# A change to a kernel

A Trainium2 kernel in raw Bass for eight cores. Each change is traced through the code before it is run; then its result is given, and at the end why.

## The inputs

From the reference program:

~~~python
kernel_name = 'mk_perceiver_d2_seqx_r8_d35dc0'
~~~

The reference program's inputs, by name, type and shape, before any split over the cores:

~~~text
x: float32 [4, 128, 128]
ctx_1024: float32 [4, 2048, 128]
mask_BxS2_bf1: bool [4, 2048]
L0_xattn_ln_x_g: float32 [128]
L0_xattn_ln_x_b: float32 [128]
L0_xattn_ln_l_g: float32 [128]
L0_xattn_ln_l_b: float32 [128]
L0_xattn_qn_g: float32 [64]
L0_xattn_kn_g: float32 [64]
L0_xattn_Wq: float32 [128, 1024]
L0_xattn_Wkv: float32 [128, 2048]
L0_xattn_Wout: float32 [1024, 128]
L0_xattn_bout: float32 [128]
L0_attn_Wq: float32 [128, 1024]
L0_attn_bq: float32 [1024]
L0_attn_Wk: float32 [128, 1024]
L0_attn_bk: float32 [1024]
L0_attn_Wv: float32 [128, 1024]
L0_attn_bv: float32 [1024]
L0_attn_Wo: float32 [1024, 128]
L0_attn_bo: float32 [128]
L0_attn_W1: float32 [128, 512]
L0_attn_b1: float32 [512]
L0_attn_W2: float32 [512, 128]
L0_attn_b2: float32 [128]
L0_attn_g1: float32 [128]
L0_attn_be1: float32 [128]
L0_attn_g2: float32 [128]
L0_attn_be2: float32 [128]
L0_ffn_Wqkv: float32 [6, 128, 3072]
L0_ffn_q_scale: float32 [6, 64]
L0_ffn_k_scale: float32 [6, 64]
L0_ffn_Wo: float32 [6, 1024, 128]
L0_ffn_ln_g: float32 [6, 128]
L0_ffn_ln_b: float32 [6, 128]
L0_ffn_W1: float32 [6, 128, 682]
L0_ffn_b1: float32 [6, 682]
L0_ffn_W2: float32 [6, 341, 128]
L0_ffn_b2: float32 [6, 128]
L1_xattn_Wq_c: float32 [128, 128]
L1_xattn_bq_c: float32 [128]
L1_xattn_Wk_s: float32 [128, 128]
L1_xattn_bk_s: float32 [128]
L1_xattn_Wv_s: float32 [128, 128]
L1_xattn_bv_s: float32 [128]
L1_xattn_Wq_s: float32 [128, 128]
L1_xattn_bq_s: float32 [128]
L1_xattn_Wk_c: float32 [128, 128]
L1_xattn_bk_c: float32 [128]
L1_xattn_Wv_c: float32 [128, 128]
L1_xattn_bv_c: float32 [128]
L1_xattn_Wg: float32 [128, 256]
L1_xattn_bg: float32 [128]
L1_attn_Wq: float32 [128, 128]
L1_attn_Wk: float32 [128, 128]
L1_attn_Wv: float32 [128, 128]
L1_attn_Wc: float32 [128, 128]
L1_attn_Ltri: float32 [16, 8, 8]
L1_ffn_router_w: float32 [8, 128]
L1_ffn_router_bias: float32 [8]
L1_ffn_sw1: float32 [128, 256]
L1_ffn_sw3: float32 [128, 256]
L1_ffn_sw2: float32 [256, 128]
L1_ffn_ew1: float32 [8, 128, 128]
L1_ffn_ew2: float32 [8, 128, 128]
~~~

## The kernel

This version passes the check below. Parts that the changes do not touch are left out, as marked.

~~~python
from contextlib import ExitStack
import concourse.bass as bass
import numpy as np
from concourse import mybir
from concourse.alu_op_type import AluOpType as ALU
F32 = mybir.dt.float32
BF16 = mybir.dt.bfloat16
F16 = mybir.dt.float16
U8 = mybir.dt.uint8
U32 = mybir.dt.uint32
ACT = mybir.ActivationFunctionType
AX = mybir.AxisListType
P = 128
CORES = 8
BATCHES = 4
B = 1
N = B * P
D = 128
H = 16
DH = 64
INNER = H * DH
PAIRS = INNER // P
CTX = 2048
CT = CTX // P
BANK = 512
# ... lines 26 to 28 left out
        self.eng, self.sem, self.done = eng, sem, 0
    def link(self, ins):
        ins.then_inc(self.sem, 1)
        self.done += 1
        self.eng.wait_ge(self.sem, self.done)
# ... lines 34 to 41 left out
def row(ap, n=P):
    return ap.rearrange("(a d) -> a d", a=1).partition_broadcast(n).rearrange("p a d -> p (a d)")
# ... lines 44 to 46 left out
    def sb(self, name, shape, dt=F32):
        return self.ctx.enter_context(self.nc.sbuf_tensor(f"{self.name}_{name}", shape, dt))
    def ps(self, name, shape, dt=F32):
        return self.ctx.enter_context(self.nc.psum_tensor(f"{self.name}_{name}", shape, dt))
    def sem(self, name):
        return self.nc.alloc_semaphore(f"{self.name}_{name}")
class Norm:
    def __init__(self, s, tiles, mhalf, name="ln"):
        self.nc, self.tiles, self.mhalf = s.nc, tiles, mhalf
# ... lines 56 to 58 left out
    def vector(self, eng, own, src, dst, count, part=None):
        nc = self.nc
        first, end = part or (0, self.tiles)
# ... lines 62 to 67 left out
        nc.vector.tensor_scalar(self.var[:, first:end], self.mv[:, first:end, 1], 1e-5, None, ALU.add).then_inc(self.var_ready, 1)
        eng.wait_ge(self.rstd_ready, count)
        for t in range(first, end):
# ... lines 71 to 73 left out
    def pool(self, eng, count, part=None):
        first, end = part or (0, self.tiles)
        eng.wait_ge(self.var_ready, count)
        self.nc.gpsimd.tensor_tensor(self.rstd[:, first:end], self.var[:, first:end], self.mhalf[:, 0:end - first], ALU.pow).then_inc(self.rstd_ready, 1)
class LinearWeights:
    NF = 4
    ROWS = ("bo", "g1", "be1", "b2", "g2", "be2")
    def __init__(self, s):
# ... lines 82 to 90 stand in the diff
        for w, n in ((self.o, "Wo"), (self.ff2, "W2")):
# ... lines 92 to 97 stand in the diff
    LOADS, CONSTANTS = 8, 3
    def __init__(self, s):
        self.qkv, self.o = s.sb("lt_w_qkv", [P, 2, 3 * INNER]), s.sb("lt_w_o", [P, 2, PAIRS, D])
# ... lines 101 to 104 left out
        self.loaded = [s.sem("lt_loaded0"), s.sem("lt_loaded1")]
    def total(self, layer):
# ... lines 107 to 111 left out
    def load(self, sp, io, layer):
# ... lines 113 to 116 left out
        sp.dma_start(self.qkv[:, u, :], of("Wqkv")).then_inc(self.loaded[u], 16)
        sp.dma_start(self.gains[:, u].rearrange("p a n -> p (a n)"), row(of("gains"))).then_inc(self.loaded[u], 16)
        sp.dma_start(self.cols[:, u, :], of("cols")).then_inc(self.loaded[u], 16)
        sp.dma_start(self.o[:, u, :, :], of("Wo").rearrange("(c p) n -> p c n", p=P)).then_inc(self.loaded[u], 16)
        sp.dma_start(self.ff1[:, u, :], of("W1")).then_inc(self.loaded[u], 16)
        sp.dma_start(self.ff2[:, u, 0:self.FT - 1, :], of("W2")[0:full, :].rearrange("(c p) n -> p c n", p=P)).then_inc(self.loaded[u], 16)
        sp.dma_start(self.ff2[0:self.FF - full, u, self.FT - 1, :], of("W2")[full:self.FF, :]).then_inc(self.loaded[u], 16)
        sp.dma_start(self.row_2[:, u, :], row(of("b2"))).then_inc(self.loaded[u], 16)
# ... lines 125 to 128 left out
        self.gate, self.cols, self.rows = s.sb("ta_w_g", [P, 2, D]), s.sb("ta_cols", [P, 2]), s.sb("ta_rows", [P, 3, D])
        self.causal = {n: s.sb("ca_" + n, [P, D]) for n in ("Wq", "Wk", "Wv", "Wc")}
        self.l_raw, self.l_mask = s.sb("ca_l_raw", [P, D // H]), s.sb("ca_l_mask", [P, D])
        self.before = s.sb("ca_before", [P, P])
# ... lines 133 to 135 left out
        self.loaded = s.sem("late_loaded")
        self.total = 16 * (4 + 1 + 2 + 3 + 4 + 3 + 8)
# ... lines 138 to 164 left out
        self.rows = s.sb("first_vectors", [self.COUNT, D])
        self.loaded = s.sem("vectors_loaded")
        self.total = 16 * (len(self.AFFINE) + 2 * len(self.GAINS))
# ... lines 168 to 178 left out
        self.w_k, self.w_q, self.cols = s.sb("ctx_w_k", [P, D]), s.sb("ctx_w_q", [P, D]), s.sb("ctx_cols", [P, 2])
        self.loaded = s.sem("ctx_w_loaded")
        self.total = 16 * 4
# ... lines 182 to 186 left out
def latent_cross_attention(nc, io, g):
    KT = CT + 1
# ... lines 189 to 191 left out
    RING = 3
    BEHIND = 2
    WARM = (24, 1, 2, 2, 0)
# ... lines 195 to 199 left out
    GROUPS = [range(a, min(a + 4, KT)) for a in range(0, KT, 4)]
    NG = len(GROUPS)
    UNITS = PAIRS * NG
    MAXIMA_AT = {0: (0, 1), 1: (2,), 2: (3, 4)}
    MAXIMA_FIRST = {0: (0,), 1: (1,), 2: (2,), 3: (3, 4)}
    OUT_AT, TOP_AT = NG - 2, NG - 1
    TABLE_AT, MASK_AT = 12, 3
    TERMS = 1 + 4
    with ExitStack() as ctx:
        s = Stage(nc, ctx, "xa")
        w_q = s.sb("w_q", [P, INNER])
        w_kv = s.sb("w_kv", [P, 2 * INNER])
        w_out = s.sb("w_out", [P, PAIRS, D])
        cols = s.sb("cols", [P, 8])
        rows = s.sb("rows", [P, 5, D])
        stat = s.sb("stat", [P, CT + 1, 6])
        mv = s.sb("mv", [P, CT + 1, 2])
        ve = s.sb("ve", [P, CT + 1])
        rstd = s.sb("rstd", [P, CT + 1])
        lat = s.sb("lat", [P, B, D])
        lat_T = s.sb("lat_T", [P, B, P])
        side = g["context"]
        ctx_raw = side.raw
# ... lines 223 to 229 stand in the diff
        keys = s.sb("keys", [P, KT, PAIRS, P])
# ... lines 231 to 261 stand in the diff
        vectors = g["vectors"]
        ctx_in = [s.sem(f"ctx_in{c}") for c in range(4)]
        w_q_in, w_k_in = s.sem("w_q_in"), s.sem("w_k_in")
        mask_in = s.sem("mask_in")
        dve_own, act_own, pool_own = s.sem("dve_own"), s.sem("act_own"), s.sem("pool_own")
        var_ready, rstd_ready = s.sem("var_ready"), s.sem("rstd_ready")
        z_ready, zT_ready, xnT_ready, xn_ready = s.sem("z_ready"), s.sem("zT_ready"), s.sem("xnT_ready"), s.sem("xn_ready")
# ... lines 269 to 273 left out
        over_ready, x_high, x_halved = s.sem("over_ready"), s.sem("x_high"), s.sem("x_halved")
        rough_ready, masked, shift_set, shift_ready, shift_turned, shiftT_ready, mask_in_rows, mask_set = (s.sem(n) for n in
            ("rough_ready", "masked", "shift_set", "shift_ready", "shift_turned", "shiftT_ready", "mask_in_rows", "mask_set"))
        sums_ready = s.sem("sums_ready")
        sim_ready, exp_ready, p_high, low_even, low_odd = (s.sem(n) for n in
            ("sim_ready", "exp_ready", "p_high", "low_even", "low_odd"))
        summed, rsum_ready, o_even, o_odd, o_turned, oT_ready, v_ready, att_ready = (s.sem(n) for n in
            ("summed", "rsum_ready", "o_even", "o_odd", "o_turned", "oT_ready", "v_ready", "att_ready"))
        latn_ready, latT_turned, latT_ready = s.sem("latn_ready"), s.sem("latT_turned"), s.sem("latT_ready")
        y_ready, x_ready = s.sem("y_ready"), s.sem("x_ready")
        mask_dram = io["mask_BxS2_bf1"]
        x_res, ident = g["x_res"], g["ident"]
        block = ctx.enter_context(nc.Block())
        def rough_banks(p, c):
            first = 2 * (c % 3) if p == 0 else 4
            return first, first + 1
        def sim_banks(u):
# ... lines 291 to 296 stand in the diff
            return 2 * (p * NG + c + 1)
        def context(b):
            return io["ctx_1024"][b].rearrange("a (p t) d -> (a p) t d", p=P)
        def mask(b):
            return mask_dram[b].partition_broadcast(P).rearrange("p a n -> p (a n)")
        @block.sync
        def _(sp):
            for c in range(4):
                tiles = slice(4 * c, 4 * c + 4)
# ... lines 306 to 312 stand in the diff
            side.load(sp, io)
            sp.wait_ge(pen_ready, 4)
            sp.wait_ge(shift_set, 3)
            for e in range(2):
                first = e * DH + 1
                for j in range(4):
                    sp.dma_start(mask_rows[first + j:first + j + 1, 0:4, :], pen[0:1, 0:CTX].rearrange("a (c j p) -> a j c p", c=4, j=4)[:, j]).then_inc(mask_in_rows, 16)
                sp.dma_start(mask_rows[first:first + 1, 4, :], pen[0:1, CTX:KEYS]).then_inc(mask_in_rows, 16)
# ... lines 321 to 324 left out
        def _(pool):
# ... lines 326 to 328 left out
            def affine_tokens(t):
                own.link(nc.gpsimd.tensor_tensor(xn[:, t, :], xn[:, t, :], own_rows[:, 0, :], ALU.mult))
                nc.gpsimd.tensor_tensor(xn[:, t, :], xn[:, t, :], own_rows[:, 1, :], ALU.add).then_inc(xn_ready, 1)
            nc.gpsimd.memset(pen[:, CTX:KEYS], 0.0)
            latent = slice(CT, CT + 1)
            for n, tiles in enumerate((latent, slice(0, 4), latent, slice(4, 8), slice(8, 12), slice(12, 16))):
                pool.wait_ge(var_ready, n + 1)
                power(rstd[:, tiles], ve[:, tiles], g["mhalf"][:, 0:tiles.stop - tiles.start]).then_inc(rstd_ready, 1)
            pool.wait_ge(affine_in, AFFINE_KEPT)
            nc.gpsimd.tensor_scalar(bounds[:, :, 0:D], rows[:, 0:4, :], 0.0, None, ALU.max)
            nc.gpsimd.tensor_scalar(bounds[:, :, D], cols[:, 0:4], 0.0, None, ALU.max)
            nc.gpsimd.tensor_scalar(below[:, :, 0:D], rows[:, 0:4, :], 0.0, None, ALU.min)
            own.link(nc.gpsimd.tensor_scalar(below[:, :, D], cols[:, 0:4], 0.0, None, ALU.min))
            own.link(nc.gpsimd.tensor_tensor(bounds[:], bounds[:], below[:], ALU.subtract))
            own.link(nc.gpsimd.tensor_tensor(bound[:], bounds[:, 0:2, :], bounds[:, 2:4, :], ALU.add))
            own.link(nc.gpsimd.tensor_scalar(bound[:, 0, :], bound[:, 0, :], NORM_MAX, None, ALU.mult))
            own.link(nc.gpsimd.tensor_tensor(bound[:, 1, :], bound[:, 0, :], bound[:, 1, :], ALU.add))
            nc.gpsimd.tensor_scalar(bound[:, 1, :], bound[:, 1, :], 2.0 ** -10, 1e-30, ALU.mult, ALU.add).then_inc(bound_ready, 1)
            nc.gpsimd.memset(shift[:], 0.0).then_inc(shift_set, 1)
            own.link(nc.gpsimd.tensor_tensor(tile_of[:], ident[:, 1:5], ident[:, DH + 1:DH + 5], ALU.add))
# ... lines 349 to 355 stand in the diff
                        k = (t - 1) % 2
                        pool.wait_ge(inv_ready, t)
# ... lines 358 to 361 left out
                    if t < NT:
                        pool.wait_ge(sums_ready, t + 1)
# ... lines 364 to 376 stand in the diff
                nc.gpsimd.tensor_tensor(x_halves[:, :, 1, 0:D], xn[:], x_halves[:, :, 0, 0:D], ALU.subtract).then_inc(x_halved, 1)
                for u in range(UNITS):
                    n = len(GROUPS[u % NG]) * P
                    pool.wait_ge(p_high, u + 1)
                    nc.gpsimd.tensor_tensor(p_T[:, u % RING, 1, 1, 0:n], prob[:, u % RING, 1, 0:n], p_T[:, u % RING, 0, 1, 0:n],
                                            ALU.subtract).then_inc(low_odd, 1)
        @block.tensor
        def _(pe):
            def project(b, t):
                if t >= LAG:
                    pe.wait_ge(kn_ready, b * NT + (t - LAG + 1))
                if t == 0:
                    pe.wait_ge(affine_in, AFFINE_KEPT)
# ... lines 390 to 413 left out
            def rough_score(p, c):
                tiles, n = slice(GROUPS[c][0], GROUPS[c][-1] + 1), len(GROUPS[c]) * P
# ... lines 416 to 434 left out
            def score(p, c):
                u = p * NG + c
                if c == 0:
                    pe.wait_ge(shiftT_ready, 2 * (p + 1))
                    if p == 0:
                        pe.wait_ge(mask_set, 1)
                        pe.wait_ge(masked, masked_until(0, NG - 1))
# ... lines 442 to 460 left out
            def gather(u):
                p, c = u // NG, u % NG
                if u == 0:
# ... lines 464 to 477 stand in the diff
                pe.wait_ge(o_even, p + 1)
                pe.wait_ge(o_odd, p + 1)
                if p + 2 < PAIRS:
                    pe.wait_ge(masked, masked_until(p + 2, NG - 1))
                for e in range(2):
                    mm = nc.tensor.transpose(bank[:, 5, e * P:(e + 1) * P], o[:, e, :], ident[:])
                mm.then_inc(o_turned, 1)
            def value(p):
                pe.wait_ge(oT_ready, p + 1)
                for e in range(2):
                    h = 2 * p + e
                    mm = nc.tensor.matmul(bank[half(e), 5, 2 * P:3 * P], w_kv[:, INNER + h * DH:INNER + (h + 1) * DH], o_T[:, e, :],
                                          start=True, stop=True)
                mm.then_inc(v_ready, 1)
            def put_out(pairs):
                pe.wait_ge(att_ready, pairs[-1] + 1)
# ... lines 494 to 497 left out
            def stay_warm(n, at=4):
                for _ in range(n):
                    nc.tensor.matmul(bank[:, at, 0:P], ident[:], ident[:], start=True, stop=True)
            pe.wait_ge(vectors.loaded, vectors.total)
# ... lines 502 to 554 left out
        def _(act):
# ... lines 556 to 567 left out
            def keep_turned(b, t):
                for h in range(2):
                    act.wait_ge(kn_turned, 2 * t + 1 + h)
                    four = slice(4 * h, 4 * h + 4)
                    if t == 0:
                        act.wait_ge(gain_ready, 1)
                        nc.scalar.activation(queries[:, four, :].rearrange("p c k -> p (c k)"), bank[:, 6 + h, :], ACT.Copy,
                                             scale=cols[:, 6:7]).then_inc(kept, 1)
                    else:
                        nc.scalar.copy(keys[:, t - 1, four, :].rearrange("p c k -> p (c k)"), bank[:, 6 + h, :]).then_inc(kept, 1)
            def keep_shift(p):
                act.wait_ge(shift_turned, p + 1)
                if p == 0:
                    act.wait_ge(shift_set, 2)
                for e in range(1 if p == 0 else 2):
                    top = slice(e * DH, e * DH + 1)
                    nc.scalar.copy(shift_T[top, p % 2, :, :], bank[top, 4, 0:P].unsqueeze(1).to_broadcast([1, 4, P])).then_inc(shiftT_ready, 1)
            def exponent(u):
                n = len(GROUPS[u % NG]) * P
                first = sim_banks(u)[0]
                act.wait_ge(sim_ready, u + 1)
                if u >= RING:
                    act.wait_ge(low_even, u - RING + 1)
                    act.wait_ge(low_odd, u - RING + 1)
                nc.scalar.activation(prob[:, u % RING, :, 0:n], bank[:, first:first + 2, 0:n], ACT.Exp, bias=exp_bias, scale=unit).then_inc(exp_ready, 1)
            def keep_prob(u):
                n = len(GROUPS[u % NG]) * P
                act.wait_ge(exp_ready, u + 1)
                if u >= RING:
                    act.wait_ge(summed, u - RING + 1)
# ... lines 598 to 604 stand in the diff
            preload(ACT.Sqrt)
# ... lines 606 to 612 stand in the diff
                                 bias=cols[:, 3:4], scale=cols[:, 2:3]).then_inc(latT_ready, 1)
            act.wait_ge(latT_ready, 1)
            nc.scalar.copy(xn_T[:, CTX:KEYS], lat_T[:, 0, :]).then_inc(xnT_ready, 1)
            def keep_context(c):
                act.wait_ge(zT_ready, c + 1)
                nc.scalar.activation(xn_T[:, c * BANK:(c + 1) * BANK], bank[:, 6 + c % 2, :], ACT.Identity,
                                     bias=cols[:, 1:2], scale=cols[:, 0:1]).then_inc(xnT_ready, 1)
            def batch(b):
# ... lines 621 to 629 left out
                act.wait_ge(xn_ready, CT + 1)
                act.wait_ge(proj_ready, NT)
                nc.scalar.copy(x_halves[:, :, 0, 0:D], xn[:]).then_inc(x_high, 1)
                keep_shift(0)
# ... lines 634 to 644 stand in the diff
                keep_out_turned(PAIRS - 1)
            for c in range(4):
                keep_context(c)
            batch(B - 1)
        @block.vector
        def _(dve):
            own = Chain(dve, dve_own)
            def statistics(src, tiles, at=0):
                for t in tiles:
                    last = nc.vector.bn_stats(stat[:, at + t, :], src[:, t, :])
                own.link(last)
                for t in tiles:
                    last = nc.vector.bn_aggr(mv[:, at + t, :], stat[:, at + t, :])
                own.link(last)
                every = slice(at + tiles[0], at + tiles[-1] + 1)
                nc.vector.tensor_scalar(ve[:, every], mv[:, every, 1], 1e-5, None, ALU.add).then_inc(var_ready, 1)
            def standardise(src, dst, tiles, rstd_count, signal=None, at=0):
# ... lines 662 to 672 left out
            def invert(b, t):
                dve.wait_ge(root_ready, b * NT + (t + 1))
                nc.vector.reciprocal(inv[:, t % 2, :], root[:, t % 2, :]).then_inc(inv_ready, 1)
# ... lines 676 to 682 left out
            def weigh_gains():
                dve.wait_ge(affine_in, AFFINE_KEPT)
# ... lines 685 to 695 left out
            def mask_part(p, c):
                lo, n = c * BANK, len(GROUPS[c]) * P
                dve.wait_ge(rough_ready, p * NG + c + 1)
                for e in range(2):
                    if p + c > 0:
                        dve.wait_ge(masked, masked_until(p, c) - 3 + e)
                    nc.vector.tensor_tensor_reduce(out=unused[:, e, 0:n], in0=bank[:, rough_banks(p, c)[e], 0:n], in1=pen[:, lo:lo + n], scale=1.0,
                                                   scalar=-3e38, op0=ALU.add, op1=ALU.max, accum_out=mx[:, e, c:c + 1]).then_inc(masked, 1)
            def row_max(p):
                dve.wait_ge(masked, masked_until(p, NG - 1))
                if p == 0:
                    dve.wait_ge(shift_set, 1)
# ... lines 708 to 710 left out
            def keep_low(u):
                n = len(GROUPS[u % NG]) * P
                dve.wait_ge(p_high, u + 1)
                nc.vector.tensor_tensor(p_T[:, u % RING, 1, 0, 0:n], prob[:, u % RING, 0, 0:n], p_T[:, u % RING, 0, 0, 0:n],
# ... lines 715 to 739 stand in the diff
                statistics(ctx_raw, range(4 * c, 4 * c + 4))
            def prepare(c, rstd_count):
                standardise(ctx_raw, z, range(4 * c, 4 * c + 4), rstd_count, signal=z_ready)
            def attention(b):
                for t in range(NT + LAG):
# ... lines 745 to 748 left out
                    if t == 2:
                        dve.wait_ge(mask_in, 16)
# ... lines 751 to 763 left out
                dve.wait_ge(shift_set, 2)
                nc.vector.tensor_copy(shift_T[DH:DH + 1, 0, :, :], bank[DH:DH + 1, 4, 0:P].unsqueeze(1).to_broadcast([1, 4, P])).then_inc(shiftT_ready, 1)
# ... lines 766 to 790 left out
            standardise(lat, lat_n, range(B), 3, at=CT).then_inc(latn_ready, 1)
# ... lines 792 to 801 left out
def linear_attention(nc, io, g):
    NF = 4
    WIDTH = DH + 1
    HALVES = 2
# ... lines 806 to 818 stand in the diff
        k_lin, k_neg, k_exp, k_phi = (s.sb(n, [P, INNER]) for n in ("k_lin", "k_neg", "k_exp", "k_phi"))
        v_one = s.sb("v_one", [P, PAIRS, 2, WIDTH])
        q_pos, q_neg, q_exp, q_phi = (s.sb(n, [P, PAIRS, P]) for n in ("q_pos", "q_neg", "q_exp", "q_phi"))
        kv = s.sb("kv", [P, PAIRS, 2, WIDTH])
        den, o_tok, o_T = s.sb("den", [P, H]), s.sb("o_tok", [P, INNER]), s.sb("o_T", [P, PAIRS, P])
        warm = s.sb("warm", [P, 1])
# ... lines 825 to 831 stand in the diff
            ("klin_ready", "v_ready", "kexp_ready", "kphi_ready", "qpos_ready", "qexp_ready", "qphi_ready"))
        kv_made, kv_first, kv_second, num_ready, o_ready, o_turned, oT_first, oT_second, wo_ready = (s.sem(n) for n in
            ("kv_made", "kv_first", "kv_second", "num_ready", "o_ready", "o_turned", "oT_first", "oT_second", "wo_ready"))
# ... lines 835 to 838 left out
        def part(i):
            return slice(i * BANK, (i + 1) * BANK)
        def sums(n, e):
            m = len(GROUPS[n])
            return bank[e * DH:(e + 1) * DH, SUM_BANK + n, 0:m * 2 * WIDTH].rearrange("p (c e n) -> p c e n", e=2, n=WIDTH)[:, :, e, :]
        def kept(n, e):
# ... lines 845 to 852 stand in the diff
        @block.gpsimd
        def _(pool):
# ... lines 855 to 861 left out
        def _(pe):
            def stay_warm(n):
                for _ in range(n):
                    nc.tensor.matmul(bank[:, WARM_BANK, 0:P], ident[:], ident[:], start=True, stop=True)
# ... lines 866 to 868 left out
            pe.wait_ge(w.loaded, w.total)
            pe.wait_ge(srcT_ready, 1)
            def project_value(i):
                nc.tensor.matmul(bank[:, V_BANK + i, :], src_T[:], w.v[:, part(i)], start=True, stop=True).then_inc(v_proj, 1)
# ... lines 873 to 877 left out
            def sum_up(n):
                pairs = GROUPS[n]
                pe.wait_ge(v_ready, 1 + pairs[-1] // PH)
# ... lines 881 to 888 left out
            project_query(0)
            pe.wait_ge(kexp_ready, HALVES)
# ... lines 891 to 903 stand in the diff
                pe.wait_ge(qphi_ready, 1 + pairs[-1] // PH)
                for j, p in enumerate(pairs):
# ... lines 906 to 908 left out
            for i in range(HALVES):
                for c in range(PH):
                    p = i * PH + c
                    if c == 0:
                        pe.wait_ge(o_ready, 2 + i)
                    mm = nc.tensor.transpose(bank[:, TURN_BANK + i, c * P:(c + 1) * P], o_tok[:, p * P:(p + 1) * P], ident[:])
                mm.then_inc(o_turned, 1)
            for p in range(PAIRS):
                if p % PH == 0:
# ... lines 918 to 924 stand in the diff
            for c in range(NF):
                nc.tensor.matmul(bank[:, F_BANK + c, 0:P], w.ff1[:, c * P:(c + 1) * P], x1_T[:], start=True, stop=True).then_inc(f_proj, 1)
            for c in range(NF):
# ... lines 928 to 934 stand in the diff
            nc.scalar.activation(warm[:], ident[:, 0:1], ACT.Exp)
            act.wait_ge(w.loaded, w.total)
            own.link(nc.scalar.mul(col_nq[:], w.col_q[:], -1.0))
            act.wait_ge(src_turned, 1)
            nc.scalar.copy(src_T[:], bank[:, K_BANK, 0:P]).then_inc(srcT_ready, 1)
            for i in range(HALVES):
                act.wait_ge(klin_ready, i + 1)
                own.link(nc.scalar.activation(k_neg[:, part(i)], k_lin[:, part(i)], ACT.Relu, scale=-1.0))
                nc.scalar.activation(k_exp[:, part(i)], k_neg[:, part(i)], ACT.Exp, scale=-1.0).then_inc(kexp_ready, 1)
            for i in range(HALVES):
# ... lines 945 to 955 left out
                nc.scalar.activation(q_exp[:, half, :], q_neg[:, half, :], ACT.Exp, scale=-1.0).then_inc(qexp_ready, 1)
            act.wait_ge(ones_ready, 1)
            for n in range(len(GROUPS)):
                act.wait_ge(kv_made, n + 1)
                nc.scalar.copy(kept(n, 1), sums(n, 1)).then_inc(kv_second, 1)
            nc.scalar.activation(warm[:], ident[:, 0:1], ACT.Gelu)
            act.wait_ge(o_turned, 1)
            nc.scalar.copy(o_T[:, 0:PH, :].rearrange("p c q -> p (c q)"), bank[:, TURN_BANK, :]).then_inc(oT_first, 1)
            act.wait_ge(x1_turned, 1)
            nc.scalar.copy(x1_T[:], bank[:, XT_BANK, 0:P]).then_inc(x1T_ready, 1)
# ... lines 966 to 969 left out
        def _(dve):
            own = Chain(dve, dve_own)
            norm.vector(dve, own, x_res, src, 1).then_inc(src_ready, 1)
            dve.wait_ge(w.loaded, w.total)
# ... lines 974 to 980 stand in the diff
            def keep_value(i):
                dve.wait_ge(v_proj, i + 1)
                nc.vector.tensor_tensor(v_one[:, i * PH:(i + 1) * PH, :, 0:DH], bank[:, V_BANK + i, :].rearrange("p (c e n) -> p c e n", e=2, n=DH),
                                        row_v[:, part(i)].rearrange("p (c e n) -> p c e n", e=2, n=DH), ALU.add).then_inc(v_ready, 1)
            def query_feature(i):
                dve.wait_ge(qpos_ready, i + 1)
                dve.wait_ge(qexp_ready, i + 1)
                half = slice(i * PH, (i + 1) * PH)
                nc.vector.tensor_tensor(q_phi[:, half, :], q_pos[:, half, :], q_exp[:, half, :], ALU.add).then_inc(qphi_ready, 1)
            def keep_sums(n):
                dve.wait_ge(kv_made, n + 1)
                nc.vector.tensor_copy(kept(n, 0), sums(n, 0)).then_inc(kv_first, 1)
            for i in range(HALVES):
# ... lines 994 to 1008 stand in the diff
                num = bank[:, MEET_BANK + n, 0:m * 2 * WIDTH].rearrange("p (h n) -> p h n", n=WIDTH)
                heads = slice(2 * pairs[0], 2 * (pairs[0] + m))
                own.link(nc.vector.tensor_scalar(den[:, heads], num[:, :, DH], 1e-6, None, ALU.add))
                own.link(nc.vector.reciprocal(den[:, heads], den[:, heads]))
                nc.vector.tensor_tensor(o_tok[:, pairs[0] * P:(pairs[0] + m) * P].rearrange("p (h n) -> p h n", n=DH), num[:, :, 0:DH],
                                        den[:, heads].unsqueeze(2).to_broadcast([P, 2 * m, DH]), ALU.mult).then_inc(o_ready, 1)
            dve.wait_ge(o_turned, 2)
# ... lines 1016 to 1019 left out
            own.link(nc.vector.tensor_tensor(x1[:, 0, :], x1[:, 0, :], rows[:, 1, :], ALU.mult))
            nc.vector.tensor_tensor(x1[:, 0, :], x1[:, 0, :], rows[:, 2, :], ALU.add).then_inc(x1_ready, 1)
# ... lines 1022 to 1028 left out
def local_transformer(nc, io, g):
# ... lines 1030 to 1032 left out
    FF = int(D * 4 * 2 / 3)
# ... lines 1034 to 1037 left out
    GROUPS = 2
    PG = PAIRS // GROUPS
    UNITS = 2 * GROUPS
    WG = PG * P
# ... lines 1042 to 1052 left out
    with ExitStack() as ctx:
# ... lines 1054 to 1068 left out
        p_T = s.sb("p_T", [P, UNITS, PG, P])
        mx = s.sb("mx", [P, UNITS, PG])
        prob = sq
        rsum = s.sb("rsum", [P, GROUPS, 2, PG])
# ... lines 1073 to 1075 left out
        bank = s.ps("bank", [P, 8, BANK])
# ... lines 1077 to 1139 left out
        def _(pe):
# ... lines 1141 to 1146 left out
            for layer in range(LAYERS):
# ... lines 1148 to 1151 left out
                def project(m):
                    first = (m % 2 == 0) * INNER + m // 2 * WG
                    nc.tensor.matmul(bank[:, m, :], xs_T[:], w_qkv[:, u, first:first + WG], start=True, stop=True).then_inc(proj_ready, 1)
                def stay_warm(n, at):
                    for i in range(n):
                        nc.tensor.matmul(bank[:, at, :], ident_b[:], band_b[:].unsqueeze(1).to_broadcast([P, PG, P]), start=True, stop=True)
# ... lines 1158 to 1281 left out
                for c in range(FT):
                    for lin, to in enumerate((GATE_BANK, LIN_BANK)):
                        first = (1 - lin) * FF + c * P
# ... lines 1285 to 1299 left out
        def _(act):
# ... lines 1301 to 1303 left out
            for layer in range(LAYERS):
# ... lines 1305 to 1326 left out
                def keep_prob(j):
                    wait(prob_turned, UNITS, j + 1)
                    nc.scalar.copy(p_T[:, j].rearrange("p c n -> p (c n)"), bank[:, PROB_BANK[j], :]).then_inc(pT_ready, 1)
# ... lines 1330 to 1383 left out
        def _(dve):
# ... lines 1385 to 1390 left out
            for layer in range(LAYERS):
# ... lines 1392 to 1438 left out
                def keep_prob():
                    wait(prob_turned, UNITS, REST + 1)
                    nc.vector.tensor_copy(p_T[:, REST].rearrange("p c n -> p (c n)"), bank[:, PROB_BANK[REST], :]).then_inc(pT_rest, 1)
# ... lines 1442 to 1481 left out
def two_way_attention(nc, ctx, g, bank):
    CK = CTX // BANK
    WARM_BANK, WARM = 0, (1, 6)
# ... lines 1485 to 1487 left out
    w, w_g, cols, rows = late.two_way, late.gate, late.cols, late.rows
# ... lines 1489 to 1492 left out
    prob, p_T = s.sb("prob", [P, CTX]), s.sb("p_T", [P, CT, P])
    tops, sums = s.sb("tops", [P, CK]), s.sb("sums", [P, CK])
    top, bias, psumr, rsum = (s.sb(n, [P, B]) for n in ("top", "bias", "psumr", "rsum"))
# ... lines 1496 to 1513 left out
    def on_pe(pe):
        def stay_warm(n):
            for _ in range(n):
                nc.tensor.matmul(bank[:, WARM_BANK, 0:P], ident[:], ident[:], start=True, stop=True)
# ... lines 1518 to 1581 left out
    def on_act(act):
# ... lines 1583 to 1586 left out
        def keep_prob(c):
            act.wait_ge(p_turned, c + 1)
            nc.scalar.copy(p_T[:, 4 * c:4 * c + 4, :].rearrange("p t q -> p (t q)"), bank[:, c % 2, :]).then_inc(pT_ready, 1)
# ... lines 1590 to 1620 left out
    def on_dve(dve):
        def keep_prob(c):
            dve.wait_ge(p_turned, c + 1)
            nc.vector.tensor_copy(p_T[:, 4 * c:4 * c + 4, :].rearrange("p t q -> p (t q)"), bank[:, c % 2, :]).then_inc(pT_by_dve, 1)
        own = Chain(dve, dve_own)
# ... lines 1626 to 1667 left out
def causal_linear_attention(nc, ctx, g, bank):
# ... lines 1669 to 1671 left out
    XT_BANK, Q_BANK, K_BANK, V_BANK, SUM_BANK, L_BANK, OUT_BANK, WARM_BANK = 0, 1, 2, 3, 4, 6, 7, 7
    WARM = (8, 4)
    s = Stage(nc, ctx, "ca")
    late = g["late"]
    w_q, w_k, w_v, w_c = (late.causal[n] for n in ("Wq", "Wk", "Wv", "Wc"))
    l_raw, l_mask, before = late.l_raw, late.l_mask, late.before
    l_blk, l_T, ll, mix = (s.sb(n, [P, D]) for n in ("l_blk", "l_T", "ll", "mix"))
    norm = Norm(s, 1, g["mhalf"])
    xn, xn_T = s.sb("xn", [P, 1, D]), s.sb("xn_T", [P, P])
# ... lines 1681 to 1683 left out
     k_ready, q_ready, outer_ready, summed, y_ready, y_turned, yT_ready, out_ready) = (s.sem(n) for n in (
        "dve_own", "l_ready", "l_turned", "lT_ready", "ll_made", "ll_ready", "mix_made", "mix_ready", "xn_ready", "xn_turned", "xnT_ready",
        "k_made", "v_made", "q_made", "k_ready", "q_ready", "outer_ready", "summed", "y_ready", "y_turned", "yT_ready", "out_ready"))
# ... lines 1687 to 1692 left out
    def on_pe(pe):
        def stay_warm(n):
            for _ in range(n):
                nc.tensor.matmul(bank[:, WARM_BANK, 0:P], ident[:], ident[:], start=True, stop=True)
# ... lines 1697 to 1734 left out
        own = Chain(dve, dve_own)
# ... lines 1736 to 1752 left out
def mixture_of_experts(nc, ctx, g, bank):
# ... lines 1754 to 1757 left out
    H_BANK, Y_BANK, WARM_BANK = (0, 1), (2, 3), 5
    WARM = (6, 0)
# ... lines 1760 to 1763 left out
    xn, xn_T = (s.sb(n, [P, B, D]) for n in ("xn", "xn_T"))
# ... lines 1765 to 1779 left out
    def on_pe(pe):
        def stay_warm(n):
            for _ in range(n):
                nc.tensor.matmul(bank[:, WARM_BANK, 0:P], ident[:], ident[:], start=True, stop=True)
# ... lines 1784 to 1826 left out
    def on_dve(dve):
        own = Chain(dve, dve_own)
# ... lines 1829 to 1838 left out
        first = own.mark(nc.vector.tensor_tensor(silu[:, 0, :], bank[:, 2, 0:N], silu[:, 0, :], ALU.mult))
# ... lines 1840 to 1881 left out
        bank = Stage(nc, ctx, "last").ps("bank", [P, 8, BANK])
# ... lines 1883 to 1941 left out
def shape_constants():
# ... lines 1943 to 1947 left out
    scale = ((half + f(0.4 * DH)) / f(1.4 * DH))[None, :] ** power[:, None]
    scale = np.concatenate([scale, scale], -1)
# ... lines 1950 to 1990 left out
        own = {f"in_{n}_dram": np.ascontiguousarray(arrays[f"in_{n}_dram"][b:b + 1]) for n in SPLIT}
        of_core.append({**arrays, **own})
    io = {n[3:-5]: nc.dram_tensor(n, a.shape, mybir.dt.from_np(a.dtype), kind="ExternalInput").ap() for n, a in of_core[0].items()}
# ... lines 1994 to 1997 left out
~~~

## The check

Each version is built for the chip and then run in the instruction-level simulator with its race detector on. The run must end, and the outputs must be finite and agree with the reference within bounds. A version can fail by a data race, a semaphore race, a deadlock, NaN or inf, wrong values, a read of memory that it has not written, or a refusal by the build. The simulator fills memory that was never written with NaN and refuses most reads of bytes that still belong to an earlier tile.

## Change 1, to the kernel above

~~~diff
--- before.py
+++ after.py
@@ -82,9 +82,10 @@
         self.q, self.k, self.v = (s.sb("la_w_" + n, [P, INNER]) for n in "qkv")
         self.o, self.ff1, self.ff2 = s.sb("la_w_o", [P, PAIRS, D]), s.sb("la_w_1", [P, self.NF * P]), s.sb("la_w_2", [P, self.NF, D])
         self.rows = s.sb("la_rows", [P, len(self.ROWS), D])
+        self.row_k, self.row_v = s.sb("la_row_k", [P, INNER]), s.sb("la_row_v", [P, INNER])
         self.col_q, self.col_1 = s.sb("la_col_q", [P, PAIRS]), s.sb("la_col_1", [P, self.NF])
         self.loaded = s.sem("la_loaded")
-        self.total = 16 * (6 + 2 + len(self.ROWS))
+        self.total = 16 * (6 + 2 + 2 + len(self.ROWS))
     def load(self, sp, io):
         for w, n in ((self.k, "Wk"), (self.v, "Wv"), (self.q, "Wq"), (self.col_q, "bq"), (self.ff1, "W1"), (self.col_1, "b1")):
             sp.dma_start(w[:], io["L0_attn_" + n]).then_inc(self.loaded, 16)
@@ -92,6 +93,8 @@
             sp.dma_start(w[:], io["L0_attn_" + n].rearrange("(c p) n -> p c n", p=P)).then_inc(self.loaded, 16)
         for j, n in enumerate(self.ROWS):
             sp.dma_start(self.rows[:, j, :], row(io["L0_attn_" + n])).then_inc(self.loaded, 16)
+        for w, n in ((self.row_k, "bk"), (self.row_v, "bv")):
+            sp.dma_start(w[:], row(io["L0_attn_" + n])).then_inc(self.loaded, 16)
 class TransformerWeights:
     FF = int(D * 4 * 2 / 3)
     FT = (FF + P - 1) // P
@@ -223,7 +226,6 @@
         xn = s.sb("xn", [P, KT, D])
         z = xn[:, 0:CT, :]
         xn_T = s.sb("xn_T", [P, KEYS])
-        maskb = s.sb("maskb", [P, CTX], U8)
         pen = s.sb("pen", [P, KEYS])
         ss, root, inv, rn = (s.sb(n, [P, 2, H]) for n in ("ss", "root", "inv", "rn"))
         err = s.sb("err", [P, H])
@@ -231,31 +233,35 @@
         queries = s.sb("queries", [P, PAIRS, P])
         keys_b = keys[:].bitcast(BF16).rearrange("p t c (k a) -> p t c k a", a=2)
         queries_b = queries[:].bitcast(BF16).rearrange("p c (k a) -> p c k a", a=2)
-        gain_rows = s.sb("gain_rows", [P, 2, DH])
         gain = s.sb("gain", [P, 8])
         unit, exp_bias = gain[:, 0:1], gain[:, 1:2]
         prob = s.sb("prob", [P, RING, 2, BANK])
         p_T = s.sb("p_T", [P, RING, 2, 2, BANK], F16)
         unused = w_q[:].bitcast(BF16)[:, 0:2 * BANK].rearrange("p (e n) -> p e n", e=2)
         sq = prob[:].rearrange("p r e n -> p (r e n)")[:, 0:2 * INNER].rearrange("p (a n) -> p a n", a=2)
-        kn = p_T[:].rearrange("p r a e n -> p (r a e n)").bitcast(F32)[:, 0:2 * INNER].rearrange("p (a n) -> p a n", a=2)
+        flat_p, flat_prob = p_T[:].rearrange("p r a e n -> p (r a e n)").bitcast(F32), prob[:].rearrange("p r e n -> p (r e n)")
+        kn = flat_p[:, 0:2 * INNER].rearrange("p (a n) -> p a n", a=2)
+        lat_n = flat_p[:, 2 * INNER:2 * INNER + B * D].rearrange("p (b d) -> p b d", d=D)
+        gain_rows = flat_p[:, 2 * INNER + B * D:2 * INNER + B * D + P].rearrange("p (a d) -> p a d", d=DH)
+        own_rows = flat_prob[:, 2 * INNER:2 * INNER + 2 * D].rearrange("p (a d) -> p a d", d=D)
+        over = flat_prob[:, 2 * INNER + 2 * D:2 * INNER + 3 * D]
         mx = s.sb("mx", [P, 2, NG])
         shift = s.sb("shift", [P, P])
         shift_T = s.sb("shift_T", [P, 2, 4, P], BF16)
         tile_of = s.sb("tile_of", [P, 4])
-        mask_rows = s.sb("mask_rows", [P, NG, P])
-        mask_T = s.sb("mask_T", [P, NG, P], BF16)
+        mask_T = w_q[:].bitcast(BF16)[:, 2 * BANK:2 * BANK + NG * P].rearrange("p (c k) -> p c k", k=P)
         rsum = s.sb("rsum", [P, 2])
         o = s.sb("o", [P, 2, D])
         o_T = s.sb("o_T", [P, 2, P])
         x_halves = s.sb("x_halves", [P, KT, 2, D + 2], F16)
+        flat_x = x_halves[:].rearrange("p t a d -> p (t a d)")
+        mask_rows = flat_x[:, 0:2 * NG * P].bitcast(F32).rearrange("p (c k) -> p c k", k=P)
+        maskb = flat_x[:, 2 * NG * P:2 * NG * P + CTX // 2].bitcast(U8)
         flat_xn = xn_T[:]
         att_T = flat_xn[:, 0:INNER].rearrange("p (c q) -> p c q", q=P)
-        bound, over = s.sb("bound", [P, 2, D + 1]), s.sb("over", [P, D])
+        bound = s.sb("bound", [P, 2, D + 1])
         bounds = keys[:, 0, :, :].rearrange("p c k -> p (c k)")[:, 0:4 * (D + 1)].rearrange("p (a d) -> p a d", a=4)
         below = keys[:, 1, :, :].rearrange("p c k -> p (c k)")[:, 0:4 * (D + 1)].rearrange("p (a d) -> p a d", a=4)
-        own_rows = s.sb("own_rows", [P, 2, D])
-        lat_n = s.sb("lat_n", [P, B, D])
         warm = gain[:, 7:8]
         bank = s.ps("bank", [P, 8, BANK])
         w_in, vectors_turned, affine_in = s.sem("w_in"), s.sem("vectors_turned"), s.sem("affine_in")
@@ -291,6 +297,8 @@
             return 2 * (u % 2), 2 * (u % 2) + 1
         def half(e):
             return slice(e * DH, (e + 1) * DH)
+        def sums_at(p):
+            return p % 2 * (BANK // 2)
         def maxima_at(p):
             return MAXIMA_FIRST if p == 0 else MAXIMA_AT
         def masked_until(p, c):
@@ -306,7 +314,7 @@
                 sp.dma_start(ctx_raw[:, tiles, :], context(slice(0, 1))[:, tiles, :]).then_inc(ctx_in[c], 16)
             sp.dma_start(w_q[:], io["L0_xattn_Wq"]).then_inc(w_q_in, 16)
             sp.dma_start(w_kv[:, 0:INNER], io["L0_xattn_Wkv"][:, 0:INNER]).then_inc(w_k_in, 16)
-            sp.dma_start(maskb[:], mask(slice(0, 1))).then_inc(mask_in, 16)
+            sp.dma_start(maskb, mask(slice(0, 1))).then_inc(mask_in, 16)
             sp.dma_start(w_kv[:, INNER:], io["L0_xattn_Wkv"][:, INNER:]).then_inc(w_in, 16)
             sp.dma_start(w_out[:], io["L0_xattn_Wout"].rearrange("(c p) n -> p c n", p=P)).then_inc(w_in, 16)
             sp.dma_start(rows[:, 4, :], row(io["L0_xattn_bout"])).then_inc(w_in, 16)
@@ -349,7 +357,7 @@
             for k in range(2):
                 last = nc.gpsimd.tensor_copy(shift_T[:, k, :, :], tile_of[:].unsqueeze(2).to_broadcast([P, 4, P]))
             last.then_inc(shift_set, 1)
-            nc.gpsimd.memset(mask_rows[:], 1.0).then_inc(shift_set, 1)
+            nc.gpsimd.memset(mask_rows, 1.0).then_inc(shift_set, 1)
             for b in range(B):
                 for t in range(NT + 1):
                     if t >= 1:
@@ -364,13 +372,13 @@
                         nc.gpsimd.tensor_scalar(ss[:, t % 2, :], ss[:, t % 2, :], 1e-16, None, ALU.max).then_inc(ss_ready, 1)
                     if t == TABLE_AT:
                         pool.wait_ge(mask_in_rows, 16 * 10)
-                        nc.gpsimd.tensor_copy(mask_T[:], mask_rows[:]).then_inc(mask_set, 1)
+                        nc.gpsimd.tensor_copy(mask_T, mask_rows).then_inc(mask_set, 1)
                     if t == 2:
                         pool.wait_ge(zT_ready, 4)
                         pool.wait_ge(over_ready, 1)
                     if 2 <= t < CT + 2:
                         affine_tokens(t - 2)
-                nc.gpsimd.tensor_tensor(xn[:, CT, :], lat[:, 0, :], over[:], ALU.mult).then_inc(xn_ready, 1)
+                nc.gpsimd.tensor_tensor(xn[:, CT, :], lat[:, 0, :], over, ALU.mult).then_inc(xn_ready, 1)
                 pool.wait_ge(xn_ready, CT + 1)
                 nc.gpsimd.memset(x_halves[:, :, 0, D:D + 1], 1.0)
                 pool.wait_ge(x_high, 1)
@@ -464,14 +472,15 @@
                     pe.wait_ge(x_halved, 1)
                 pe.wait_ge(low_even, u + 1)
                 pe.wait_ge(low_odd, u + 1)
-                if c == 0 and p > 0:
-                    pe.wait_ge(o_even, p)
-                    pe.wait_ge(o_odd, p)
+                if c == 0 and p > 1:
+                    pe.wait_ge(o_even, p - 1)
+                    pe.wait_ge(o_odd, p - 1)
+                first = sums_at(p)
                 for j, t in enumerate(GROUPS[c]):
                     for e in range(2):
                         for i, (x_half, p_half) in enumerate(((0, 0), (1, 0), (0, 1))):
                             n = D + 1 if x_half == 0 else D
-                            mm = nc.tensor.matmul(bank[:, 6 + e, 0:n], p_T[:, u % RING, p_half, e, j * P:(j + 1) * P], x_halves[:, t, x_half, 0:n],
+                            mm = nc.tensor.matmul(bank[:, 6 + e, first:first + n], p_T[:, u % RING, p_half, e, j * P:(j + 1) * P], x_halves[:, t, x_half, 0:n],
                                                   start=(t == 0 and i == 0), stop=(t == KT - 1 and i == 2))
                 mm.then_inc(summed, 1)
             def turn_gathered(p):
@@ -598,7 +607,7 @@
                 nc.scalar.copy(p_T[:, u % RING, 0, :, 0:n], prob[:, u % RING, :, 0:n]).then_inc(p_high, 1)
             def keep_gathered(p):
                 act.wait_ge(rsum_ready, p + 1)
-                nc.scalar.activation(o[:, 0, :], bank[:, 6, 0:D], ACT.Copy, scale=rsum[:, 0:1]).then_inc(o_even, 1)
+                nc.scalar.activation(o[:, 0, :], bank[:, 6, sums_at(p):sums_at(p) + D], ACT.Copy, scale=rsum[:, 0:1]).then_inc(o_even, 1)
             def keep_out_turned(p):
                 act.wait_ge(o_turned, p + 1)
                 nc.scalar.activation(o_T[:].rearrange("p e q -> p (e q)"), bank[:, 5, 0:2 * P], ACT.Copy, scale=bound[:, 1, D:D + 1]).then_inc(oT_ready, 1)
@@ -606,7 +615,7 @@
             act.wait_ge(vectors_turned, 1)
             nc.scalar.copy(cols[:, 0:vectors.COUNT], bank[:, 1, 2 * P:2 * P + vectors.COUNT]).then_inc(affine_in, 1)
             nc.scalar.copy(rows[:, 0:4, :].rearrange("p a d -> p (a d)"), bank[:, 0, :]).then_inc(affine_in, 1)
-            nc.scalar.copy(gain_rows[:], bank[:, 1, 0:2 * P].rearrange("p (a d) -> p a d", a=2)[:, :, 0:DH]).then_inc(affine_in, 1)
+            nc.scalar.copy(gain_rows, bank[:, 1, 0:2 * P].rearrange("p (a d) -> p a d", a=2)[:, :, 0:DH]).then_inc(affine_in, 1)
             act.wait_ge(affine_in, AFFINE_KEPT)
             act.wait_ge(latT_turned, 1)
             nc.scalar.activation(lat_T[:].rearrange("p b t -> p (b t)"), bank[:, 5, 0:N], ACT.Identity,
@@ -634,11 +643,11 @@
                 for u in range(UNITS):
                     p, c = u // NG, u % NG
                     exponent(u)
+                    if c == OUT_AT and p > 0:
+                        keep_out_turned(p - 1)
                     keep_prob(u)
                     if c == BEHIND - 1 and p > 0:
                         keep_gathered(p - 1)
-                    if c == OUT_AT and p > 0:
-                        keep_out_turned(p - 1)
                     if c == TOP_AT and p + 1 < PAIRS:
                         keep_shift(p + 1)
                 keep_gathered(PAIRS - 1)
@@ -715,25 +724,27 @@
                                         ALU.subtract).then_inc(low_even, 1)
             def normalise_gathered(p):
                 dve.wait_ge(summed, NG * (p + 1))
-                nc.vector.reciprocal(rsum[:], bank[:, 6:8, D]).then_inc(rsum_ready, 1)
+                if p > 0:
+                    dve.wait_ge(o_even, p)
+                nc.vector.reciprocal(rsum[:], bank[:, 6:8, sums_at(p) + D]).then_inc(rsum_ready, 1)
                 dve.wait_ge(rsum_ready, p + 1)
                 if p > 0:
                     dve.wait_ge(o_turned, p)
-                nc.vector.tensor_scalar(o[:, 1, :], bank[:, 7, 0:D], rsum[:, 1:2], None, ALU.mult).then_inc(o_odd, 1)
+                nc.vector.tensor_scalar(o[:, 1, :], bank[:, 7, sums_at(p):sums_at(p) + D], rsum[:, 1:2], None, ALU.mult).then_inc(o_odd, 1)
             def attend(p):
                 dve.wait_ge(v_ready, p + 1)
                 nc.vector.tensor_copy(att_T[:, p, :], bank[:, 5, 2 * P:3 * P]).then_inc(att_ready, 1)
             def affine():
                 dve.wait_ge(affine_in, AFFINE_KEPT)
-                own.link(nc.vector.tensor_tensor(lat[:], lat_n[:], rows[:, 2:3, :].to_broadcast([P, B, D]), ALU.mult))
+                own.link(nc.vector.tensor_tensor(lat[:], lat_n, rows[:, 2:3, :].to_broadcast([P, B, D]), ALU.mult))
                 nc.vector.tensor_tensor(lat[:], lat[:], rows[:, 3:4, :].to_broadcast([P, B, D]), ALU.add)
             def bound_tokens():
                 dve.wait_ge(bound_ready, 1)
-                own.link(nc.vector.reciprocal(over[:], bound[:, 1, 0:D]))
-                nc.vector.tensor_tensor(own_rows[:], rows[:, 0:2, :], over[:].unsqueeze(1).to_broadcast([P, 2, D]), ALU.mult).then_inc(over_ready, 1)
+                own.link(nc.vector.reciprocal(over, bound[:, 1, 0:D]))
+                nc.vector.tensor_tensor(own_rows, rows[:, 0:2, :], over.unsqueeze(1).to_broadcast([P, 2, D]), ALU.mult).then_inc(over_ready, 1)
             def mask_penalty(c):
                 tiles = slice(4 * c, 4 * c + 4)
-                nc.vector.tensor_scalar(pen[:, c * BANK:(c + 1) * BANK].rearrange("a (t p) -> a t p", p=P), maskb[:].rearrange("a (p t) -> a t p", p=P)[:, tiles, :],
+                nc.vector.tensor_scalar(pen[:, c * BANK:(c + 1) * BANK].rearrange("a (t p) -> a t p", p=P), maskb.rearrange("a (p t) -> a t p", p=P)[:, tiles, :],
                                         1.0, BIG, ALU.subtract, ALU.mult).then_inc(pen_ready, 1)
             def measure(c):
                 dve.wait_ge(ctx_in[c], 16)
@@ -806,13 +817,13 @@
     PH = PAIRS // HALVES
     GROUPS = [range(0, 3), range(3, 6), range(6, PAIRS)]
     K_BANK, V_BANK, Q_BANK, SUM_BANK, MEET_BANK, TURN_BANK = 0, 2, 4, 0, 3, 6
-    WARM = (5, 4, 9, 8)
+    WARM = (5, 9, 8)
     WO_BANK, XT_BANK, F_BANK, Y_BANK, WARM_BANK = 0, 1, 2, 6, 7
     with ExitStack() as ctx:
         s = Stage(nc, ctx, "la")
         w = g["linear"]
         rows = w.rows
-        row_k, row_v = s.sb("row_k", [P, INNER]), s.sb("row_v", [P, INNER])
+        row_k, row_v = w.row_k, w.row_v
         col_nq = s.sb("col_nq", [P, PAIRS])
         norm = Norm(s, 1, g["mhalf"])
         src, src_o, src_T = s.sb("src", [P, 1, D]), s.sb("src_o", [P, D]), s.sb("src_T", [P, P])
@@ -825,7 +836,7 @@
         h, x1, x1_T, x1_2, res = s.sb("h", [P, 1, D]), s.sb("x1", [P, 1, D]), s.sb("x1_T", [P, P]), s.sb("x1_2", [P, D]), s.sb("res", [P, D])
         f_T = s.sb("f_T", [P, NF, P])
         bank = s.ps("bank", [P, 8, BANK])
-        row_k_in, row_v_in, dve_own, act_own = s.sem("row_k_in"), s.sem("row_v_in"), s.sem("dve_own"), s.sem("act_own")
+        dve_own, act_own = s.sem("dve_own"), s.sem("act_own")
         ones_ready, src_ready, src_turned, srcT_ready, k_proj, v_proj, q_proj = (s.sem(n) for n in
             ("ones_ready", "src_ready", "src_turned", "srcT_ready", "k_proj", "v_proj", "q_proj"))
         klin_ready, v_ready, kexp_ready, kphi_ready, qpos_ready, qexp_ready, qphi_ready = (s.sem(n) for n in
@@ -845,8 +856,6 @@
             return kv[e * DH:(e + 1) * DH, GROUPS[n][0]:GROUPS[n][-1] + 1, e, :]
         @block.sync
         def _(sp):
-            sp.dma_start(row_k[:], row(io["L0_attn_bk"])).then_inc(row_k_in, 16)
-            sp.dma_start(row_v[:], row(io["L0_attn_bv"])).then_inc(row_v_in, 16)
             g["transformer"].load_constants(sp, io)
             for layer in range(2):
                 g["transformer"].load(sp, io, layer)
@@ -891,13 +900,12 @@
             project_value(0)
             pe.wait_ge(v_ready, 1)
             project_query(1)
+            pe.wait_ge(qexp_ready, 1)
+            project_value(1)
             pe.wait_ge(ones_ready, 1)
             sum_up(0)
-            pe.wait_ge(qexp_ready, 1)
-            project_value(1)
             sum_up(1)
             sum_up(2)
-            stay_warm(WARM[1])
             for n, pairs in enumerate(GROUPS):
                 pe.wait_ge(kv_first, n + 1)
                 pe.wait_ge(kv_second, n + 1)
@@ -918,7 +926,7 @@
                     pe.wait_ge((oT_first, oT_second)[p // PH], 1)
                 mm = nc.tensor.matmul(bank[:, WO_BANK, 0:D], o_T[:, p, :], w.o[:, p, :], start=(p == 0), stop=(p == PAIRS - 1))
             mm.then_inc(wo_ready, 1)
-            stay_warm(WARM[2])
+            stay_warm(WARM[1])
             pe.wait_ge(x1_ready, 1)
             nc.tensor.transpose(bank[:, XT_BANK, 0:P], x1[:, 0, :], ident[:]).then_inc(x1_turned, 1)
             pe.wait_ge(x1T_ready, 1)
@@ -928,7 +936,7 @@
                 pe.wait_ge(f_ready, c + 1)
                 mm = nc.tensor.matmul(bank[:, Y_BANK, 0:D], f_T[:, c, :], w.ff2[:, c, :], start=(c == 0), stop=(c == NF - 1))
             mm.then_inc(y_ready, 1)
-            stay_warm(WARM[3])
+            stay_warm(WARM[2])
         @block.scalar
         def _(act):
             own = Chain(act, act_own)
@@ -974,7 +982,6 @@
             dve.wait_ge(src_ready, 1)
             nc.vector.tensor_tensor(src_o[:], src[:, 0, :], rows[:, 0, :], ALU.add)
             nc.vector.tensor_tensor(res[:], x_res[:, 0, :], rows[:, 5, :], ALU.add)
-            dve.wait_ge(row_k_in, 16)
             for i in range(HALVES):
                 dve.wait_ge(k_proj, i + 1)
                 nc.vector.tensor_tensor(k_lin[:, part(i)], bank[:, K_BANK + i, :], row_k[:, part(i)], ALU.add).then_inc(klin_ready, 1)
@@ -994,15 +1001,14 @@
                 dve.wait_ge(kexp_ready, i + 1)
                 nc.vector.scalar_tensor_tensor(out=k_phi[:, part(i)], in0=k_lin[:, part(i)], scalar=0.0, in1=k_exp[:, part(i)],
                                                op0=ALU.max, op1=ALU.add).then_inc(kphi_ready, 1)
-            dve.wait_ge(row_v_in, 16)
             dve.wait_ge(ones_ready, 1)
             keep_value(0)
             query_feature(0)
             keep_value(1)
             keep_sums(0)
+            query_feature(1)
             keep_sums(1)
             keep_sums(2)
-            query_feature(1)
             for n, pairs in enumerate(GROUPS):
                 dve.wait_ge(num_ready, n + 1)
                 m = len(pairs)
~~~

### Trace

1. Hunks in order.
 - `LinearWeights`: adds `row_k`, `row_v`, two loads, and a larger `total`.
 - Cross attention buffers: `maskb` and `mask_rows` go into `x_halves`, `mask_T` into `w_q`, `lat_n` and `gain_rows` into `p_T`, `own_rows` and `over` into `prob`.
 - `sums_at(p)`: new column offset 0 or 256 in banks 6 and 7.
 - DMA, Pool, ACT and DVE operands follow the new views.
 - `gather`: waits on `o_even`/`o_odd` loosened from p to p-1.
 - ACT: `keep_out_turned` moved before `keep_prob`.
 - `normalise_gathered`: new wait `o_even >= p`.
 - Linear attention: biases taken from `w`, `row_k_in`/`row_v_in` removed, PE and DVE order changed, `WARM` shortened.

2. `LinearWeights` count. Loads are 6 + 2 + 6 + 2 = 16, and `total` is 16 * (6+2+2+6) = 256. These agree. DVE runs `dve.wait_ge(w.loaded, w.total)` before it reads `row_k` and `row_v`, which covers the removed waits.

3. Space in cross attention. Removed: 2048 + 512 + 2560 + 1280 + 512 + 1024 + 512 = 8448 bytes. Added: 8192. Cross attention shrinks by 256 bytes. Totals of the other stages cannot be formed from the printed lines.

4. View bounds. `p_T` is 3*2*2*512 = 6144 F16, or 3072 F32. `kn` takes 0:2048, `lat_n` 2048:2176, `gain_rows` 2176:2304. `prob` has 3072 F32: `sq` 0:2048, `own_rows` 2048:2304, `over` 2304:2432. `x_halves` has 17*2*130 = 4420 F16, with NG = 5: `mask_rows` takes 0:1280, `maskb` 1280:2304. `w_q` holds 2048 BF16: `unused` 0:1024, `mask_T` 1024:1664. No pair overlaps, and every start is aligned to its dtype.

5. Can `exponent(2)` overwrite `own_rows` or `over` before Pool has read them? `prob[:, 2]` starts at F32 2048, so it is the overwriting unit. Before any exponent ACT runs `act.wait_ge(xn_ready, CT + 1)`, which is 17: sixteen from `affine_tokens` and one from the multiply that reads `over`. All Pool readers are complete.

6. Can `keep_prob(2)` overwrite `lat_n` or `gain_rows`? It starts at F32 2048 of `p_T`. The DVE read of `lat_n` is linked and precedes the token that Pool forms from `lat`, which is inside the 17. The PE transpose of `lat_n` precedes `latT_turned`, on which ACT waited. `gain_rows` is consumed under `weigh_gains`; ACT waits for `gain_ready` in `keep_turned` at t = 0, though the signalling line is left out.

7. Can `x_halves` be filled while mask data is needed? DVE reads of `maskb` give `pen_ready`; SP waits for 4, then issues ten mask-row DMAs. Pool waits for 16 * 10 at t = 12, copies to `mask_T`, and afterwards forms tokens 10 to 15 and the latent token. Both the Pool memset of column D and the ACT copy follow `xn_ready` 17. The row memset raises `shift_set` to 3 before the row DMAs. This chain holds.

8. Can `mask_T` overwrite live weights in `w_q`? At t = 12 Pool has already waited `sums_ready >= 13`, so the early query projection is finished. PE reads `mask_T` after `mask_set`.

9. Linear order. PE issues `project_value(1)` after `qexp_ready` 1, which depends on ACT and the first query projection only. DVE then runs `keep_value(0)`, `query_feature(0)`, `keep_value(1)`, `keep_sums(0)`, `query_feature(1)`. `keep_sums(0)` needs `sum_up(0)`, and `query_feature(1)` needs `project_query(1)`, issued earlier. No cycle appears. `sum_up(1)` waits `v_ready` 1 + 5//4 = 2, so bank 3 is read before the first meet matmul writes it. `WARM` indices 1 and 2 fit three entries.

10. Does the moved `keep_out_turned` deadlock? At c = 3 it waits `o_turned >= p`, which needs `o_even` p (ACT, c = 1) and `o_odd` p. With gathers two units behind, nothing printed in that chain needs `p_high` of the current unit. The PE schedule is partly left out; no cycle is shown.

11. `gather` bytes. For p = 0 columns are 0:129, for p = 1 256:385, for p = 2 0:129 again after `o_even`, `o_odd` >= 1. `start` clears written bits over the whole bank, but the previous pair's group has finished, so its data remain. `rsum` is protected by `dve.wait_ge(o_even, p)` and by the `turn_gathered` chain. Values are sound.

12. `gather` banks. Take p = 1, c = 0, u = 5. The matmul writes `bank[:, 6 + e, 256:385]` on all partitions. Its waits are `low_even` 6, `low_odd` 6 and no `o_even`, since `p > 1` is false. Meanwhile `normalise_gathered(0)` waits `summed` 5, raised by the immediately preceding gather, and reads `bank[:, 6:8, 128]`; ACT then reads `bank[:, 6, 0:128]`, and DVE `bank[:, 7, 0:128]`. Is anything else placing these reads before the writes? `low_even` 6 comes from `keep_low(5)`, `p_high` 6 from `keep_prob(5)`; ACT's `keep_gathered(0)` comes only after `keep_prob(6)`. ACT's read is thus not ahead of either wait. The intervening score's waits are partly left out, but the printed signals do not carry `o_even`.

13. The Trainium skill's PSUM page says that two engines on one bank and 32-partition quadrant at once collide even at disjoint columns, and that the hardware does not arbitrate. Columns 0:129 and 256:385 share one 2 KiB bank on every quadrant. The same position recurs at p = 2: `o_even` 1 orders pair 0's reads, not pair 1's, and so on to p = 7.

14. Weighing. The SBUF aliases close through `xn_ready` 17, `sums_ready` and the mask chain, and the linear reordering closes. The half-bank accumulation is byte-disjoint but leaves PE writes in banks 6 and 7 unordered with ACT and DVE reads of the same banks. The forecast is a PSUM bank conflict; the main doubt is whether an unseen PE wait restores the order or the detector judges by bytes only.

Verdict before the run: it fails with a data race (chance of passing: 45 in 100).

### Result

The version failed with a data race.

~~~text
PsumBankConflict: PSUM bank conflict (core 0): PE WRITE(xa_bank) and the earlier DVE READ(xa_bank) both use PSUM bank 6, partitions 0-31, and nothing orders them: the earlier instruction is DVE instruction #194 and engine PE is only synchronized with DVE instructions through #193.
Prior Instruction I-3210 : DVE Reciprocal wait:S[xa_summed]>=5 out=[dt.float32@xa_rsum_set:[[2, 128], [1, 2]]] in=[dt.float32@xa_bank_set+3200:[[4096, 128], [512, 2]]]  update:S[xa_rsum_ready]++1
Current Instruction I-1091 :  PE Matmult wait:S[xa_low_odd]>=6 out=[dt.float32@xa_bank_set+3328:[[4096, 128], [1, 129]]] in=[dt.float16@xa_x_halves_set:[[4420, 128], [1, 129]], dt.float16@xa_p_T_set+4096:[[6144, 128], [1, 128]]] start_tensor_calc=True stop_tensor_calc=False tile_size=(128, 128) tile_position=(0, 0) 
~~~

## Trying a fix

Step 12 names it: at u = 5, `gather` writes bank 6 from offset 3328 behind `low_even` 6 and `low_odd` 6, while the DVE Reciprocal waiting `xa_summed` 5 reads it. PE is synchronized only through DVE #193, not #194. Restoring both waits for pair p-1 orders the ACT reads too.

~~~diff
--- before.py
+++ after.py
@@ -473,7 +473,7 @@
                 pe.wait_ge(low_even, u + 1)
                 pe.wait_ge(low_odd, u + 1)
-                if c == 0 and p > 1:
-                    pe.wait_ge(o_even, p - 1)
-                    pe.wait_ge(o_odd, p - 1)
+                if c == 0 and p > 0:
+                    pe.wait_ge(o_even, p)
+                    pe.wait_ge(o_odd, p)
                 first = sums_at(p)
                 for j, t in enumerate(GROUPS[c]):
~~~

`o_even` p and `o_odd` p follow all reads of pair p-1 in banks 6 and 7, so every later pair's writes are ordered. The same waits stood in the passing kernel, and ACT raises `o_even` at c = 1, before the moved `keep_out_turned`. The remaining risks are that move against unprinted PE order, and a hidden fault in the reordered linear attention. No space total changes, so passing is likely. Chance of passing: 85 in 100.

The patched version passed the check.

The pass confirms that `o_even` p and `o_odd` p order pair p's writes behind the reads of pair p-1, and that the moved `keep_out_turned` and the linear reordering also pass; the patched version was not run on a chip. The patch cures the fault. It gives up the overlap of one pair's gather with the readers of the previous pair, so the offset from `sums_at(p)` no longer buys a looser wait.

## Why change 1 failed

The rule that decides the case is the one in the message and on the Trainium skill's PSUM page: two engines conflict by bank and 32-partition quadrant, even at disjoint columns. Before the change, `pe.wait_ge(o_even, p)` and `pe.wait_ge(o_odd, p)` protected banks 6 and 7.

A chip would be harmed if the accesses overlap: the PSUM page reports error 1004 and wrong reads. No run shown here measured that overlap on a chip.

The trace in hindsight. The forecast before the first run was right. Steps 12 and 13 decided it, and both hold. The failing run settles step 14's doubt: the detector judges by bank, and no PE wait in the left-out lines orders the Reciprocal. ACT's read in `keep_gathered(0)` as a second conflicting access is likely, not named by the message. Steps 6, 8, 9 and 10 lean on left-out lines (the `gain_ready` signal, `project`, parts of the query features, PE's schedule). The patched version passed with those parts in it, and its outputs agreed with the reference, which supports them and step 11's values under the restored waits.

To carry over. When a change double-buffers PSUM accumulators by column offset and relaxes the wait on their readers, check that the two buffers lie in different banks (or different 32-partition quadrants), or that another wait still orders the writes and the reads, because disjoint columns do not separate PE writes from ACT or DVE reads.
